# A change to a kernel

A Trainium2 kernel in raw Bass. Each change is traced through the code before it is run; then its result is given, and at the end why.

## The inputs

From the reference program:

~~~python
kernel_name = 'mk_gnn_resnorm_d4_gnn_r64_6b2bac'
~~~

The reference program's inputs, by name, type and shape:

~~~text
x: float32 [128, 768]
src: int32 [2048]
dst: int32 [2048]
edge_attr_32: float32 [2048, 32]
edge_type_3: int32 [2048]
node_type_6: int32 [128]
L0_gnn_W1: float32 [768, 6144]
L0_gnn_a_src1: float32 [8, 768]
L0_gnn_a_dst1: float32 [8, 768]
L0_gnn_b1: float32 [6144]
L0_gnn_W2: float32 [6144, 768]
L0_gnn_a_src2: float32 [1, 768]
L0_gnn_a_dst2: float32 [1, 768]
L0_gnn_b2: float32 [768]
L1_gnn_W_type: float32 [6, 768, 768]
L1_gnn_b_type: float32 [6, 768]
L1_gnn_msg_W1: float32 [1536, 768]
L1_gnn_msg_b1: float32 [768]
L1_gnn_msg_W2: float32 [768, 768]
L1_gnn_msg_b2: float32 [768]
L1_gnn_edge_W1: float32 [32, 192]
L1_gnn_edge_b1: float32 [192]
L1_gnn_edge_W2: float32 [192, 1]
L1_gnn_edge_b2: float32 [1]
L1_gnn_agg_W1: float32 [768, 768]
L1_gnn_agg_b1: float32 [768]
L1_gnn_agg_W2: float32 [768, 768]
L1_gnn_agg_b2: float32 [768]
L1_gnn_out_W: float32 [768, 768]
L1_gnn_out_b: float32 [768]
L1_gnn_ln_g: float32 [768]
L1_gnn_ln_b: float32 [768]
L2_gnn_W1: float32 [768, 2048]
L2_gnn_a1_src: float32 [4, 512]
L2_gnn_a1_dst: float32 [4, 512]
L2_gnn_b1: float32 [2048]
L2_gnn_W2: float32 [2048, 768]
L2_gnn_a2_src: float32 [1, 768]
L2_gnn_a2_dst: float32 [1, 768]
L2_gnn_b2: float32 [768]
L3_gnn_W1: float32 [3, 768, 768]
L3_gnn_q1: float32 [768, 4]
L3_gnn_k1: float32 [768, 4]
L3_gnn_b1: float32 [768]
L3_gnn_W2: float32 [3, 768, 768]
L3_gnn_q2: float32 [768, 1]
L3_gnn_k2: float32 [768, 1]
L3_gnn_b2: float32 [768]
~~~

## The kernel

This version passes the check below. Parts that the changes do not touch are left out, as marked.

~~~python
from contextlib import ExitStack
import concourse.bass as bass
from concourse import mybir
F32 = mybir.dt.float32
F32R = mybir.dt.float32r
BF16 = mybir.dt.bfloat16
I32 = mybir.dt.int32
U32 = mybir.dt.uint32
ALU = mybir.AluOpType
ACT = mybir.ActivationFunctionType
P = 128
D = 768
KT = D // P
HALF = D // 2
E = 2048
ET = E // P
EA = 32
H4 = D // 4
TYPES = 6
REL = 3
H0 = 8
H2 = 4
# ... lines 23 to 25 left out
SLOPE = 0.2
EPS = 1e-5
TINY = 1e-16
BIG = 1e30
RAW = 4
SPLIT = 4
AHEAD = 3
CHUNK = 3 * D
def build(nc, io, out):
    ctx = ExitStack()
    with ctx:
        def sb(name, shape, dt=F32):
            return ctx.enter_context(nc.sbuf_tensor(name, shape, dt))
        def ps(name):
            return ctx.enter_context(nc.psum_tensor(name, [P, 2, 512], F32))
        def sem(name):
            return ctx.enter_context(nc.semaphore(name))
        chunks = []
        def tiles(w):
            return w.rearrange("(k p) n -> p k n", p=P)
        def add(view):
            chunks.append(view)
            return len(chunks) - 1
# ... lines 49 to 84 left out
        N = len(chunks)
# ... lines 86 to 93 left out
        X = sb("X", [P, D])
        Hs = sb("Hs", [P, 2, D])
        tmp = sb("tmp", [P, 3, D])
        G = sb("G", [P, 6, D])
        bias = sb("bias", [P, 6, D])
        ident = sb("ident", [P, P])
        ones = sb("ones", [P, P])
        iota = sb("iota", [P, REL * P], I32)
        iotap = sb("iotap", [P, 1], I32)
        cnt3 = sb("cnt3", [P, REL, P])
        far3 = sb("far3", [P, REL, P])
        cnt = sb("cnt", [P, P])
        far = sb("far", [P, P])
        att = sb("att", [P, 4, P])
        biasT = sb("biasT", [P, 64])
        idx = sb("idx", [P, 3, ET], I32)
        nty = sb("nty", [P, 1], I32)
        idf = sb("idf", [P, 2, ET])
        typ = sb("typ", [P, TYPES], U32)
        tyo = sb("tyo", [TYPES, P])
        ew = sb("ew", [P, ET])
        ewhl = sb("ewhl", [P, ET, 2], F32R)
        sew = sb("sew", [P, 1])
        eb2 = sb("eb2", [P, 1])
        alph = sb("alph", [P, 2])
# ... lines 119 to 122 left out
        mv = sb("mv", [P, 4])
        neghalf = sb("neghalf", [P, 1])
        ohk = bias[:, 0:4, :].rearrange("p a b -> p (a b)").bitcast(BF16).rearrange("p (t n) -> p t n", t=ET)
        ohd = bias[:, 4:6, :].rearrange("p a b -> p (a b)")[:, 0:ET * P // 2].bitcast(BF16).rearrange("p (t n) -> p t n", t=ET)
        rows = G[:, :, :].rearrange("p a b -> p (a b)").bitcast(I32)
        rowT = [rows[:, j * E:(j + 1) * E].rearrange("p (m t) -> p t m", t=ET) for j in range(2)]
        ea = tmp[:, 0, 0:ET * (EA + 1)].rearrange("p (t c) -> p t c", t=ET)
        eaT = tmp[0:EA + 1, 1:3, :].rearrange("p a b -> p (a b)")[:, 0:8 * P]
        eW1 = Hs[0:EA + 1, 0, 0:H4]
        eW2 = Hs[:, 0, H4:2 * H4]
        bst = Hs[0:64, 0, 2 * H4:2 * H4 + P]
        tyr = Hs[0:TYPES, 0, 2 * H4 + P:2 * H4 + 2 * P].bitcast(I32)
        bty = G[0:TYPES, 0, :]
        junk = tmp[:, 2, :]
        diag, sc, wt, wtT = (att[:, j, :] for j in range(4))
        HP, AC, TP, SB = (ps(name) for name in ("HP", "AC", "TP", "SB"))
        def two(pair):
            return pair[:, :, 0:HALF]
        def cols(buf):
            return buf.rearrange("p (h n) -> p h n", h=2)
        def half(buf, h):
            return buf[:, h * HALF:(h + 1) * HALF]
# ... lines 145 to 148 left out
        used = sem("used")
        made = {}
        def ev(name):
            if name not in made:
                made[name] = sem(name)
            return made[name]
        G0, G0F, G2, G2F = 0, H0, H0 + 1, H0 + 1 + H2
        NG = G2F + 1
        def width(g):
            return C2 if G2 <= g < G2F else D
        def inner(g):
            return g if g <= G0F else g - 1
        def arow(g):
            s = 0 if g < G0F else (2 if g % 2 == 0 else 4)
            return [G[:, s + j, 0:width(g)] for j in range(2)]
        def hbuf(g):
            return Hs[:, g % 2, 0:width(g)]
        def elbuf(g, j):
            return el[:, 2 * (g % 2) + j, 0:width(g)]
        def shape_of(n):
            _, k, c = chunks[n].shape
            return k, c
        def cut(n):
            k, c = shape_of(n)
            return (k - 1) * c
        def w_of(buf, n):
            k, c = shape_of(n)
            return buf[:, n % SPLIT, 0:k * c].rearrange("p (k c) -> p k c", k=k)
        block = ctx.enter_context(nc.Block())
        BIAS_SLOT = {"L0_gnn_b2": 0, "L1_gnn_msg_b1": 1, "L1_gnn_msg_b2": 2, "L1_gnn_agg_b1": 3,
                     "L1_gnn_agg_b2": 4, "L1_gnn_out_b": 5, "L1_gnn_ln_g": 2, "L1_gnn_ln_b": 0,
                     "L2_gnn_b2": 1, "L3_gnn_b2": 4, "L3_gnn_b1": 3}
        def bc(v):
            return v.partition_broadcast(P)
        @block.sync
        def _(sp):
            def chunk(n):
                if n >= RAW:
                    sp.wait_ge(lo_dve, n - RAW + 1)
                    sp.wait_ge(lo_pool, n - RAW + 1)
                k, c = shape_of(n)
                sp.dma_start(raw[:, n % RAW, 0:k * c].rearrange("p (k c) -> p k c", k=k), chunks[n])\
                  .then_inc(raw_landed[n % RAW], 16)
            def load_bias(name):
                sp.dma_start(bias[:, BIAS_SLOT[name], :], bc(io[name])).then_inc(ev("ld_" + name), 16)
            def load_arow(g, a, b):
                src, dst = arow(g)
                sp.dma_start(src, bc(a)).then_inc(ev(f"arow{g}"), 16)
                sp.dma_start(dst, bc(b)).then_inc(ev(f"arow{g}"), 16)
            sp.dma_start(X[:, :], io["x"]).then_inc(ev("ld_x"), 16)
            for n in range(N):
                chunk(n)
                if n == L0W1[1, 1]:
                    sp.wait_ge(ev("counted"), 1)
                    load_bias("L0_gnn_b2")
                if n == L0W2[6, 0]:
                    sp.wait_ge(ev("abc"), H0)
                    load_arow(G0F, io["L0_gnn_a_src2"][0], io["L0_gnn_a_dst2"][0])
                if n == L0W2[7, 1]:
                    sp.wait_ge(ev("dots"), H0)
                    sp.dma_start(bty, io["L1_gnn_b_type"]).then_inc(ev("ld_bty"), 16)
                    for name in ("msg_b1", "msg_b2", "agg_b1", "agg_b2", "out_b"):
                        load_bias("L1_gnn_" + name)
                    sp.wait_ge(ev("x_biased"), 1)
                    load_bias("L1_gnn_ln_b")
                if n == L1T[2, 0]:
                    sp.wait_ge(ev("dots"), G0F + 1)
                    sp.wait_ge(ev("type_bias"), 1)
                    sp.dma_start(rows[:, 0:E], bc(io["src"])).then_inc(ev("rows"), 16)
                    sp.dma_start(rows[:, E:2 * E], bc(io["dst"])).then_inc(ev("rows"), 16)
                if n == L1D["out_W", 0]:
                    sp.wait_ge(ev("ts_src"), 2 * 4)
                    load_bias("L1_gnn_ln_g")
                if n == L2W1[0, 0]:
                    sp.wait_ge(ev("oh_made"), ET)
                    for g in (G2, G2 + 1):
                        load_arow(g, io["L2_gnn_a1_src"][g - G2], io["L2_gnn_a1_dst"][g - G2])
                    sp.wait_ge(ev("ts_src"), 2 * 4)
                    load_bias("L2_gnn_b2")
                    load_bias("L3_gnn_b2")
                if n == L2W1[2, 1]:
                    sp.wait_ge(ev("dots"), G2 + 1)
                    g = G2 + 2
                    load_arow(g, io["L2_gnn_a1_src"][g - G2], io["L2_gnn_a1_dst"][g - G2])
                if n == L2W1[3, 1]:
                    sp.wait_ge(ev("dots"), G2 + 2)
                    g = G2 + 3
                    load_arow(g, io["L2_gnn_a1_src"][g - G2], io["L2_gnn_a1_dst"][g - G2])
                if n == L2W2[2, 0]:
                    sp.wait_ge(ev("dots"), G2 + 3)
                    load_arow(G2F, io["L2_gnn_a2_src"][0], io["L2_gnn_a2_dst"][0])
                    load_bias("L3_gnn_b1")
            sp.wait_ge(ev("dots"), NG)
            sp.dma_start(G[:, 4, :], bc(io["L3_gnn_q2"].rearrange("d a -> (d a)"))).then_inc(ev("qk2"), 16)
            sp.dma_start(G[:, 5, :], bc(io["L3_gnn_k2"].rearrange("d a -> (d a)"))).then_inc(ev("qk2"), 16)
            sp.wait_ge(ev("normed"), 2)
            sp.dma_start(out, X[:, :]).then_inc(ev("stored"), 16)
            sp.wait_ge(ev("stored"), 16)
        @block.tensor
        def _(pe):
            def wait_chunk(n):
                pe.wait_ge(hi_ready, n + 1)
                pe.wait_ge(lo_dve, n + 1)
                pe.wait_ge(lo_pool, n + 1)
            def dense(outs, left, n, kts, start, stop):
                wait_chunk(n)
                k, c = shape_of(n)
                hi, lo = w_of(whi, n), w_of(wlo, n)
                for o, (a, b) in outs:
                    for j, kt in enumerate(kts):
                        for m, (x, w) in enumerate(((left(0, kt), hi), (left(0, kt), lo), (left(1, kt), hi))):
                            last = pe.matmul(o, x, w[:, j, a:b], start=start and j == 0 and m == 0,
                                             stop=stop and j == k - 1 and m == 2)
                last.then_inc(used, 1)
            def left_x(i, kt):
                return xT[:, i, kt * P:(kt + 1) * P]
            def halves(pair):
                return [(pair[:, h, 0:HALF], (h * HALF, (h + 1) * HALF)) for h in range(2)]
            def product(pair, ns):
                for a, n in enumerate(ns):
                    dense(halves(pair), left_x, n, range(3 * a, 3 * a + 3), a == 0, a == 1)
            def transposes(k, src):
                for h in range(2):
                    if k == 0:
                        pe.wait_ge(ev("ld_x"), 16)
                    else:
                        pe.wait_ge(ev("ts_src"), 2 * (k - 1) + h + 1)
                    for j in range(3):
                        c = (3 * h + j) * P
                        last = pe.transpose(TP[:, h, j * P:(j + 1) * P], src[:, c:c + P], ident[:, :])
                    last.then_inc(ev("ts_out"), 1)
            def xt_ready(k):
                pe.wait_ge(ev("ts_hi"), 2 * k + 2)
                pe.wait_ge(ev("ts_lo"), 2 * k + 2)
            def w1(g, a, n):
                if a == 0 and g > 0:
                    pe.wait_ge(ev("h_out"), g)
                o = halves(HP) if width(g) == D else [(HP[:, 0, :], (0, C2))]
                dense(o, left_x, n, range(3 * a, 3 * a + 3), a == 0, a == 1)
            def spread(g):
                pe.wait_ge(ev("diag"), g + 1)
                pe.matmul(SB[:, 0, 0:P], ones[:, :], diag, start=True, stop=True).then_inc(ev("spread"), 1)
            def turn(g):
                pe.wait_ge(ev("weights"), g + 1)
                pe.transpose(SB[:, 1, 0:P], wt, ident[:, :]).then_inc(ev("turned"), 1)
            def aggregate_T(g):
                pe.wait_ge(ev("turned_out"), g + 1)
                if inner(g) > 0:
                    pe.wait_ge(ev("z"), inner(g))
                for k in range(width(g) // P):
                    last = pe.matmul(TP[:, k // 3, (k % 3) * P:(k % 3 + 1) * P],
                                     hbuf(g)[:, k * P:(k + 1) * P], wtT, start=True, stop=True)
                last.then_inc(ev("summed"), 1)
            def w2(g, a, n, first, final):
                if a == 0:
                    pe.wait_ge(ev("el_hi"), inner(g) + 1)
                    pe.wait_ge(ev("el_lo"), inner(g) + 1)
                k, _ = shape_of(n)
                def left(i, kt):
                    return elbuf(g, i)[:, kt * P:(kt + 1) * P]
                dense(halves(AC), left, n, range(k * a, k * a + k), first and a == 0, final and a == 1)
            def gat(g0, heads, W1, W2):
                for i in range(heads + 2):
                    g = g0 + i
                    if i < heads:
                        w1(g, 0, W1[i, 0])
                    if 1 <= i <= heads:
                        spread(g - 1)
                    if i < heads:
                        w1(g, 1, W1[i, 1])
                    if 1 <= i <= heads:
                        turn(g - 1)
                    if i >= 2:
                        w2(g - 2, 0, W2[i - 2, 0], i == 2, i == heads + 1)
                    if 1 <= i <= heads:
                        aggregate_T(g - 1)
                    if i >= 2:
                        w2(g - 2, 1, W2[i - 2, 1], i == 2, i == heads + 1)
                g = g0 + heads
                spread(g)
                turn(g)
                pe.wait_ge(ev("turned_out"), g + 1)
                for h in range(2):
                    pe.matmul(HP[:, h, 0:HALF], wtT, half(hbuf(g), h), start=True, stop=True)\
                      .then_inc(ev("summed_h"), 1)
            pe.wait_ge(ev("consts"), 5)
            transposes(0, X)
            pe.wait_ge(ev("onehots"), 2)
            for t in range(ET):
                last = pe.matmul(HP[:, 0, 0:REL * P], ohd[:, t, :], ohk[:, t, :], start=t == 0, stop=t == ET - 1)
            last.then_inc(ev("counted"), 1)
            pe.wait_ge(ev("ld_edge"), 16 * 7)
            pe.transpose(TP[:, 1, HALF:HALF + 64], bst, ident[0:64, 0:64]).then_inc(ev("bst"), 1)
            pe.wait_ge(ev("ea_ones"), 1)
            for q in range(2):
                if q:
                    pe.wait_ge(ev("ea_out"), 1)
                for j in range(8):
                    last = pe.transpose(SB[0:EA + 1, j // 4, (j % 4) * P:(j % 4 + 1) * P], ea[:, 8 * q + j, :], ident[:, :])
                last.then_inc(ev("ea_T"), 1)
                pe.wait_ge(ev("ea_out"), q + 1)
                for j in range(4):
                    n = 4 * q + j
                    if n == 0:
                        pe.wait_ge(ev("cnt_out"), 1)
                    if n >= 2:
                        pe.wait_ge(ev("ew_dot"), n - 1)
                    for m in range(2):
                        last = pe.matmul(HP[:, n % 2, m * H4:(m + 1) * H4], eaT[:, (2 * j + m) * P:(2 * j + m + 1) * P],
                                         eW1, start=True, stop=True)
                    last.then_inc(ev("edge_hidden"), 1)
            pe.wait_ge(ev("ew_dot"), ET // 2)
            xt_ready(0)
            gat(G0, H0, L0W1, L0W2)
            pe.wait_ge(ev("ld_bty"), 16)
            pe.wait_ge(ev("tyo"), 1)
            for h in range(2):
                last = pe.matmul(AC[:, h, 0:HALF], tyo[:, :], half(bty, h), start=True, stop=True)
# ... lines 367 to 454 left out
        def _(act):
            at = [0]
            def split_to(n):
                while at[0] <= min(n, N - 1):
                    m = at[0]
                    act.wait_ge(raw_landed[m % RAW], 16 * (m // RAW + 1))
                    if m >= SPLIT:
                        act.wait_ge(used, m - SPLIT + 1)
                    k, c = shape_of(m)
                    act.activation(whi[:, m % SPLIT, 0:k * c], raw[:, m % RAW, 0:k * c], ACT.Copy).then_inc(hi_ready, 1)
                    at[0] += 1
            def ts_hi(k, func=ACT.Copy):
                for h in range(2):
                    act.wait_ge(ev("ts_out"), 2 * k + h + 1)
                    act.activation(half(xT[:, 0, :], h), TP[:, h, 0:HALF], func).then_inc(ev("ts_hi"), 1)
            def expo(g):
                act.wait_ge(ev("lowest"), g + 1)
                act.activation(wt, sc, ACT.Exp, bias=red[:, 0:1], scale=-1.0).then_inc(ev("exped"), 1)
            def turned_out(g):
                act.wait_ge(ev("turned"), g + 1)
                act.activation(wtT, SB[:, 1, 0:P], ACT.Copy).then_inc(ev("turned_out"), 1)
            def h_out(g, n):
                act.wait_ge(used, n + 1)
                if inner(g) >= 2:
                    act.wait_ge(ev("summed"), inner(g) - 1)
                src = AC if g in (G0F, G2F) else HP
                o, i = (cols(hbuf(g)), two(src)) if width(g) == D else (hbuf(g), src[:, 0, :])
                act.activation(o, i, ACT.Copy).then_inc(ev("h_out"), 1)
            def elu_exp(g):
                act.wait_ge(ev("zmin"), inner(g) + 1)
                c = width(g)
                act.activation(tmp[:, 1, 0:c], tmp[:, 1, 0:c], ACT.Exp).then_inc(ev("elu_exp"), 1)
            def el_hi(g):
                act.wait_ge(ev("elu"), inner(g) + 1)
                act.activation(elbuf(g, 0), tmp[:, 0, 0:width(g)], ACT.Copy).then_inc(ev("el_hi"), 1)
            def gat(g0, heads, W1, W2):
                n = W1[0, 0]
                for i in range(heads + 2):
                    g = g0 + i
                    if i < heads:
                        n = W1[i, 0]
                        split_to(n + AHEAD)
                    if 1 <= i <= heads:
                        expo(g - 1)
                    if i < heads:
                        n = W1[i, 1]
                        split_to(n + AHEAD)
                    if 1 <= i <= heads:
                        turned_out(g - 1)
                    if i < heads:
                        h_out(g, n)
                    if i >= 2:
                        n = W2[i - 2, 0]
                        split_to(n + AHEAD)
                        n = W2[i - 2, 1]
                        split_to(n + AHEAD)
                    if 1 <= i <= heads:
                        elu_exp(g - 1)
                        el_hi(g - 1)
                g = g0 + heads
                h_out(g, n)
                expo(g)
                turned_out(g)
                split_to(n + 1 + AHEAD)
            for j, name in enumerate(("dst", "src", "edge_type_3")):
                act.dma_start(idx[:, j, :], io[name].rearrange("(p t) -> p t", t=ET)).then_inc(ev("ld_idx"), 16)
            act.dma_start(nty[:, :], io["node_type_6"].rearrange("(p a) -> p a", a=1)).then_inc(ev("ld_idx"), 16)
            act.dma_start(tyr, io["node_type_6"].partition_broadcast(TYPES)).then_inc(ev("ld_idx"), 16)
            act.dma_start(ea[:, :, 0:EA], io["edge_attr_32"].rearrange("(p t) c -> p t c", t=ET)).then_inc(ev("ld_edge"), 16)
            act.dma_start(eW1[0:EA, :], io["L1_gnn_edge_W1"]).then_inc(ev("ld_edge"), 16)
            act.dma_start(eW1[EA:EA + 1, :], io["L1_gnn_edge_b1"].rearrange("(a n) -> a n", a=1)).then_inc(ev("ld_edge"), 16)
            act.dma_start(eW2, bc(io["L1_gnn_edge_W2"].rearrange("n a -> (n a)"))).then_inc(ev("ld_edge"), 16)
            act.dma_start(eb2[:, :], bc(io["L1_gnn_edge_b2"])).then_inc(ev("ld_edge"), 16)
            act.dma_start(bst[0:H0 * KT, :], io["L0_gnn_b1"].rearrange("(a n) -> a n", n=P)).then_inc(ev("ld_edge"), 16)
            act.dma_start(bst[H0 * KT:64, :], io["L2_gnn_b1"].rearrange("(a n) -> a n", n=P)).then_inc(ev("ld_edge"), 16)
            for j, name in enumerate(("L0_gnn_a_src1", "L0_gnn_a_dst1")):
                for q in range(4):
                    act.dma_start(G[32 * q:32 * q + 1, 2 + 2 * j:4 + 2 * j, :], io[name][2 * q:2 * q + 2, :])\
                       .then_inc(ev("ld_rows"), 16)
            act.dma_start(qk[:, :, 0:H3], tiles(io["L3_gnn_q1"])).then_inc(ev("ld_qk"), 16)
            act.dma_start(qk[:, :, H3:2 * H3], tiles(io["L3_gnn_k1"])).then_inc(ev("ld_qk"), 16)
            ts_hi(0)
            split_to(0)
            act.wait_ge(ev("bst"), 1)
            act.activation(biasT[:, :], TP[:, 1, HALF:HALF + 64], ACT.Copy).then_inc(ev("biasT"), 1)
            for q in range(2):
                act.wait_ge(ev("ea_T"), q + 1)
                if q:
                    act.wait_ge(ev("edge_hidden"), 4)
                act.activation(eaT.rearrange("p (a n) -> p a n", a=2), SB[0:EA + 1, :, :], ACT.Copy).then_inc(ev("ea_out"), 1)
                split_to(q + 1)
            act.wait_ge(ev("ew_dot"), ET // 2)
            act.wait_ge(ev("eb2_neg"), 1)
            act.activation(ew[:, :], ew[:, :], ACT.Exp, bias=eb2[:, 0:1], scale=-1.0).then_inc(ev("ew_exp"), 1)
            gat(G0, H0, L0W1, L0W2)
            ts_hi(1)
            for t in range(TYPES):
                for a in range(2):
                    split_to(L1T[t, a] + AHEAD)
                if t == 0:
                    act.wait_ge(ev("ew_done"), 1)
                    act.activation(ewhl[:, :, 0], ew[:, :], ACT.Copy).then_inc(ev("ew_hi"), 1)
            ts_hi(2)
            for a in range(2):
                split_to(L1M[a] + AHEAD)
            act.wait_ge(used, L1M[1] + 1)
            act.activation(cols(pq[:, 0, :]), two(HP), ACT.Copy).then_inc(ev("pq_hi"), 1)
            for a in range(2, 4):
                split_to(L1M[a] + AHEAD)
            act.wait_ge(ev("q_sum"), 1)
            act.activation(pq[:, 2, :], tmp[:, 2, :], ACT.Copy).then_inc(ev("pq_hi"), 1)
            for t in range(ET):
                act.wait_ge(ev("gathered"), t + 1)
# ... lines 568 to 572 left out
                if t >= 2:
                    act.wait_ge(ev("scattered"), t - 1)
                act.activation(el[:, 2 * (t % 2), :], tmp[:, t % 2, :], ACT.Copy).then_inc(ev("r_hi"), 1)
                if t % 4 == 3:
                    split_to(L1M[3] + 1 + min(t // 4, AHEAD))
# ... lines 578 to 586 left out
            for layer in (1, 2):
                if layer == 2:
                    act.wait_ge(ev("zmin"), inner(NG))
                    act.activation(tmp[:, 1, :], tmp[:, 1, :], ACT.Exp).then_inc(ev("elu_exp"), 1)
                    ts_hi(9)
                for r in range(REL):
# ... lines 593 to 595 left out
                    if layer == 1 and r == 0:
                        act.wait_ge(ev("dots"), NG)
                    act.activation(cols(G[:, r, :]), two((HP, SB)[r % 2]), ACT.Copy).then_inc(ev("xr_out"), 1)
                    if layer == 1:
# ... lines 600 to 603 left out
                for hd in range(H3 if layer == 1 else 1):
# ... lines 605 to 609 left out
                    if hd:
                        act.wait_ge(ev("summed3"), hd)
                    act.activation(Hs[:, 0, 0:REL * P], SB[:, 1, 0:REL * P], ACT.Copy).then_inc(ev("turned3_out"), 1)
        @block.vector
        def _(dve):
            at = [0]
            count = {}
            def done(ins, name, by=1):
                count[name] = count.get(name, 0) + by
                ins.then_inc(ev(name), by)
                dve.wait_ge(ev(name), count[name])
            def step(ins):
                done(ins, "vector_step")
            def split_to(n):
                while at[0] <= min(n, N - 1):
                    m = at[0]
                    dve.wait_ge(hi_ready, m + 1)
                    c = cut(m)
                    dve.tensor_tensor(wlo[:, m % SPLIT, 0:c], raw[:, m % RAW, 0:c],
                                      whi[:, m % SPLIT, 0:c].bitcast(F32), ALU.subtract).then_inc(lo_dve, 1)
                    at[0] += 1
            def ts_lo(k, relu=False):
                for h in range(2):
                    dve.wait_ge(ev("ts_hi"), 2 * k + h + 1)
                    hi = half(xT[:, 0, :], h).bitcast(F32)
                    if relu:
                        ins = dve.scalar_tensor_tensor(half(xT[:, 1, :], h), TP[:, h, 0:HALF], 0.0, hi, ALU.max, ALU.subtract)
                    else:
                        ins = dve.tensor_tensor(half(xT[:, 1, :], h), TP[:, h, 0:HALF], hi, ALU.subtract)
                    ins.then_inc(ev("ts_lo"), 1)
            def dots(g):
                dve.wait_ge(ev("h_out"), g + 1)
                if g < G0F:
                    dve.wait_ge(ev("abc"), g + 1)
                else:
                    dve.wait_ge(ev(f"arow{g}"), 32)
                c = width(g)
                for j in range(2):
                    ins = dve.tensor_tensor_reduce(junk[:, 0:c], hbuf(g), arow(g)[j], 1.0, 0.0, ALU.mult, ALU.add,
                                                   alph[:, j:j + 1])
                    if j:
                        done(ins, "dots")
                    else:
                        step(ins)
                if g:
                    dve.wait_ge(ev("spread"), g)
                dve.tensor_scalar(diag, ident[:, :], alph[:, 0:1], None, ALU.mult).then_inc(ev("diag"), 1)
            def scores(g):
                dve.wait_ge(ev("spread"), g + 1)
                step(dve.tensor_scalar(sc, SB[:, 0, 0:P], -1.0, alph[:, 1:2], ALU.mult, ALU.subtract))
                step(dve.scalar_tensor_tensor(sc, sc, SLOPE, sc, ALU.mult, ALU.min))
                done(dve.tensor_tensor_reduce(sc, sc, far[:, :], 1.0, 3e38, ALU.add, ALU.min, red[:, 0:1]), "lowest")
            def weights(g):
                dve.wait_ge(ev("exped"), g + 1)
                step(dve.tensor_tensor_reduce(wt, wt, cnt[:, :], 1.0, 0.0, ALU.mult, ALU.add, red[:, 1:2]))
                if g >= G2:
                    step(dve.tensor_scalar(red[:, 1:2], red[:, 1:2], TINY, None, ALU.add))
                step(dve.reciprocal(red[:, 1:2], red[:, 1:2]))
                done(dve.tensor_scalar(wt, wt, red[:, 1:2], None, ALU.mult), "weights")
            def elu_in(g):
                dve.wait_ge(ev("summed"), inner(g) + 1)
                c = width(g)
                for b in range(2):
                    k0, k1 = 3 * b, min(3 * b + 3, c // P)
                    first = (g * KT if g < G0F else H0 * KT + (g - G2) * (C2 // P)) + k0
                    m = k1 - k0
                    ins = dve.tensor_tensor(tmp[:, 0, k0 * P:k1 * P].rearrange("p (k n) -> p k n", k=m),
                                            TP[:, b, 0:m * P].rearrange("p (k n) -> p k n", k=m),
                                            biasT[:, first:first + m].unsqueeze(2).broadcast_to((P, m, P)), ALU.add)
                    if b:
                        done(ins, "z")
                    else:
                        step(ins)
                done(dve.tensor_scalar(tmp[:, 1, 0:c], tmp[:, 0, 0:c], 0.0, None, ALU.min), "zmin")
            def elu_end(g):
                dve.wait_ge(ev("elu_exp"), inner(g) + 1)
                c = width(g)
                done(dve.scalar_tensor_tensor(tmp[:, 0, 0:c], tmp[:, 1, 0:c], -1.0, tmp[:, 0, 0:c], ALU.add, ALU.max), "elu")
                dve.wait_ge(ev("el_hi"), inner(g) + 1)
                done(dve.tensor_tensor(elbuf(g, 1), tmp[:, 0, 0:c], elbuf(g, 0).bitcast(F32), ALU.subtract), "el_lo")
            def stats(k, src):
                for h in range(2):
                    step(dve.bn_stats(st[:, h, :], half(src, h)))
                step(dve.bn_aggr(mv[:, 0:2], st[:, :, :].rearrange("p a b -> p (a b)")))
                done(dve.tensor_scalar(mv[:, 2:3], mv[:, 1:2], EPS, None, ALU.add), "variance")
                dve.wait_ge(ev("rstd"), k + 1)
            def norm_x(k, last=False):
                stats(k, X[:, :])
                for h in range(2):
                    ins = dve.tensor_scalar(half(X[:, :], h), half(X[:, :], h), mv[:, 0:1], mv[:, 3:4], ALU.subtract, ALU.mult)
                    if last:
                        done(ins, "normed")
                    else:
                        done(ins, "ts_src")
            def gat(g0, heads, W1, W2, b2, ts, f):
                n = W1[0, 0]
                for i in range(heads + 2):
                    g = g0 + i
                    if i < heads:
                        n = W1[i, 0]
                        split_to(n + AHEAD)
                    if 1 <= i <= heads:
                        scores(g - 1)
                    if i < heads:
                        n = W1[i, 1]
                        split_to(n + AHEAD)
                    if 1 <= i <= heads:
                        weights(g - 1)
                    if i >= 2:
                        n = W2[i - 2, 0]
                        split_to(n + AHEAD)
                    if i < heads:
                        dots(g)
                    if 1 <= i <= heads:
                        elu_in(g - 1)
                    if i >= 2:
                        n = W2[i - 2, 1]
                        split_to(n + AHEAD)
                    if 1 <= i <= heads:
                        elu_end(g - 1)
                    if i == 2:
                        add_bias(b2, ts)
                g = g0 + heads
                dots(g)
                scores(g)
                weights(g)
                split_to(n + 1 + AHEAD)
                residual(f)
            def add_bias(name, ts):
                dve.wait_ge(ev("ld_" + name), 16)
                dve.wait_ge(ev("ts_out"), 2 * ts + 2)
                done(dve.tensor_tensor(X[:, :], X[:, :], bias[:, BIAS_SLOT[name], :], ALU.add), "x_biased")
            def residual(f):
                for h in range(2):
                    dve.wait_ge(ev("summed_h"), 2 * f + h + 1)
                    step(dve.tensor_tensor(half(X[:, :], h), HP[:, h, 0:HALF], half(X[:, :], h), ALU.add))
            dve.memset(ea[:, :, EA], 1.0).then_inc(ev("ea_ones"), 1)
            ts_lo(0)
            dve.wait_ge(ev("consts"), 5)
            dve.wait_ge(ev("ld_idx"), 16 * 5)
            step(dve.tensor_copy(idf[:, 0, :], idx[:, 0, :]))
            step(dve.scalar_tensor_tensor(idf[:, 1, :], idx[:, 2, :], float(P), idx[:, 1, :], ALU.mult, ALU.add))
            for j, (o, m) in enumerate(((ohd, P), (ohk, REL * P))):
                dve.tensor_tensor(o, iota[:, 0:m].unsqueeze(1).broadcast_to((P, ET, m)),
                                  idf[:, j, :].unsqueeze(2).broadcast_to((P, ET, m)), ALU.is_equal).then_inc(ev("onehots"), 1)
                split_to(j)
            step(dve.tensor_scalar(typ[:, :], iota[:, 0:TYPES], nty[:, 0:1], None, ALU.is_equal))
            done(dve.tensor_scalar(tyo[:, :], tyr, iotap[0:TYPES, 0:1], None, ALU.is_equal), "tyo")
            dve.wait_ge(ev("counted"), 1)
            done(dve.tensor_copy(cnt3[:, :, :].rearrange("p r n -> p (r n)"), HP[:, 0, 0:REL * P]), "cnt_out")
            step(dve.tensor_scalar(far3[:, :, :], cnt3[:, :, :], 0.5, BIG, ALU.is_lt, ALU.mult))
            step(dve.tensor_tensor(cnt[:, :], ident[:, :], cnt3[:, 0, :], ALU.add))
            for r in range(1, REL):
                step(dve.tensor_tensor(cnt[:, :], cnt[:, :], cnt3[:, r, :], ALU.add))
            step(dve.tensor_scalar(far[:, :], cnt[:, :], 0.5, BIG, ALU.is_lt, ALU.mult))
            dve.wait_ge(ev("ld_edge"), 16 * 7)
            done(dve.tensor_scalar(eb2[:, :], eb2[:, :], -1.0, None, ALU.mult), "eb2_neg")
            for n in range(ET // 2):
                dve.wait_ge(ev("edge_hidden"), n + 1)
                for m in range(2):
                    ins = dve.scalar_tensor_tensor(tmp[:, 2, HALF:HALF + H4], HP[:, n % 2, m * H4:(m + 1) * H4], 0.0, eW2,
                                                   ALU.max, ALU.mult, accum_out=ew[:, 2 * n + m:2 * n + m + 1])
                    if m:
                        done(ins, "ew_dot")
                    else:
                        step(ins)
            dve.wait_ge(ev("ew_exp"), 1)
            step(dve.tensor_scalar(ew[:, :], ew[:, :], 1.0, None, ALU.add))
            done(dve.reciprocal(ew[:, :], ew[:, :]), "ew_done")
            dve.wait_ge(ev("biasT"), 1)
            gat(G0, H0, L0W1, L0W2, "L0_gnn_b2", 0, 0)
            norm_x(0)
            ts_lo(1)
            for name in ("out_b", "ln_b"):
                b = bias[:, BIAS_SLOT["L1_gnn_" + name], :]
# ... lines 785 to 801 left out
            dve.wait_ge(ev("pq_hi"), 1)
            dve.tensor_tensor(cols(pq[:, 1, :]), two(HP), cols(pq[:, 0, :].bitcast(F32)), ALU.subtract).then_inc(ev("pq_lo"), 1)
            dve.wait_ge(ev("ts_out"), 6)
            dve.wait_ge(ev("ld_L1_gnn_agg_b2"), 16)
# ... lines 806 to 811 left out
            dve.wait_ge(ev("pq_hi"), 2)
            dve.tensor_tensor(pq[:, 3, :], tmp[:, 2, :], pq[:, 2, :].bitcast(F32), ALU.subtract).then_inc(ev("pq_lo"), 1)
            def edge_onehots(t):
                if t >= 2:
                    dve.wait_ge(ev("gathered"), t - 1)
                if t >= 4:
                    dve.wait_ge(ev("scattered"), t - 3)
                for j, row in enumerate((rowT[0], rowT[1])):
                    dve.tensor_scalar(oh[:, t % 2, j, :], row[:, t, :], iotap[:, 0:1], None, ALU.is_equal)
                dve.tensor_scalar(ohe[:, t % 4, :], iota[:, 0:P], idf[:, 0, t:t + 1], None, ALU.is_equal).then_inc(ev("oh_made"), 1)
            for j in range(2):
                dve.wait_ge(ev("rows"), 32)
# ... lines 824 to 888 left out
                    def by_rel(buf):
                        return buf.rearrange("p (r n) -> p r n", r=REL)
                    def spread_rel(c):
                        return qkn[:, c, :].unsqueeze(2).broadcast_to((P, REL, P))
# ... lines 893 to 923 left out
            def split_to(n):
                while at[0] <= min(n, N - 1):
                    m = at[0]
                    pool.wait_ge(hi_ready, m + 1)
                    k, c = shape_of(m)
                    a = cut(m)
                    pool.tensor_tensor(wlo[:, m % SPLIT, a:k * c], raw[:, m % RAW, a:k * c],
                                       whi[:, m % SPLIT, a:k * c].bitcast(F32), ALU.subtract).then_inc(lo_pool, 1)
                    at[0] += 1
# ... lines 933 to 943 left out
            def power(k):
                pool.wait_ge(ev("variance"), k + 1)
                pool.tensor_tensor(mv[:, 3:4], mv[:, 2:3], neghalf[:, :], ALU.pow).then_inc(ev("rstd"), 1)
            def gat(g0, heads, W1, W2):
                n = W1[0, 0]
                for i in range(heads + 2):
                    for k in range(2):
                        if i < heads:
                            n = W1[i, k]
                            split_to(n + AHEAD)
                    for k in range(2):
                        if i >= 2:
                            n = W2[i - 2, k]
                            split_to(n + AHEAD)
                    if g0 == G0 and i + 1 < heads:
                        spread_vectors(i + 1)
# ... lines 960 to 983 left out
INPUTS = ["x", "src", "dst", "edge_attr_32", "edge_type_3", "node_type_6",
# ... lines 985 to 990 left out
def kernel(**inputs):
# ... lines 992 to 995 left out
    arrays, io = {}, {}
    for name in INPUTS:
        a = np.ascontiguousarray(inputs[name])
        arrays[name + "_dram"] = a
        io[name] = nc.dram_tensor(name + "_dram", a.shape, mybir.dt.from_np(a.dtype), kind="ExternalInput").ap()
    out = nc.dram_tensor("out_dram", (P, D), F32, kind="ExternalOutput").ap()
# ... lines 1002 to 1005 left out
~~~

## The check

Each version is built for the chip and then run in the instruction-level simulator with its race detector on. The run must end, and the outputs must be finite and agree with the reference within bounds. A version can fail by a data race, a semaphore race, a deadlock, NaN or inf, wrong values, a read of memory that it has not written, or a refusal by the build. The simulator fills memory that was never written with NaN and refuses most reads of bytes that still belong to an earlier tile.

## Change 1, to the kernel above

~~~diff
--- before.py
+++ after.py
@@ -126,12 +126,13 @@
         ohd = bias[:, 4:6, :].rearrange("p a b -> p (a b)")[:, 0:ET * P // 2].bitcast(BF16).rearrange("p (t n) -> p t n", t=ET)
         rows = G[:, :, :].rearrange("p a b -> p (a b)").bitcast(I32)
         rowT = [rows[:, j * E:(j + 1) * E].rearrange("p (m t) -> p t m", t=ET) for j in range(2)]
-        ea = tmp[:, 0, 0:ET * (EA + 1)].rearrange("p (t c) -> p t c", t=ET)
-        eaT = tmp[0:EA + 1, 1:3, :].rearrange("p a b -> p (a b)")[:, 0:8 * P]
-        eW1 = Hs[0:EA + 1, 0, 0:H4]
-        eW2 = Hs[:, 0, H4:2 * H4]
-        bst = Hs[0:64, 0, 2 * H4:2 * H4 + P]
-        tyr = Hs[0:TYPES, 0, 2 * H4 + P:2 * H4 + 2 * P].bitcast(I32)
+        ea = bias[:, 1, 0:ET * (EA + 1)].rearrange("p (t c) -> p t c", t=ET)
+        eaT = bias[0:EA + 1, 2:4, :].rearrange("p a b -> p (a b)")[:, 0:8 * P]
+        ejunk = bias[:, 4, 0:H4]
+        eW1 = bias[0:EA + 1, 5, D - 2 * H4:D - H4]
+        eW2 = bias[:, 5, D - H4:D]
+        bst = Hs[0:64, 0, 0:P]
+        tyr = Hs[0:TYPES, 1, 0:P].bitcast(I32)
         bty = G[0:TYPES, 0, :]
         junk = tmp[:, 2, :]
         diag, sc, wt, wtT = (att[:, j, :] for j in range(4))
@@ -200,6 +201,7 @@
                 chunk(n)
                 if n == L0W1[1, 1]:
                     sp.wait_ge(ev("counted"), 1)
+                    sp.dma_start(ea[:, :, 0:EA], io["edge_attr_32"].rearrange("(p t) c -> p t c", t=ET)).then_inc(ev("ld_ea"), 16)
                     load_bias("L0_gnn_b2")
                 if n == L0W2[6, 0]:
                     sp.wait_ge(ev("abc"), H0)
@@ -300,6 +302,8 @@
                                      hbuf(g)[:, k * P:(k + 1) * P], wtT, start=True, stop=True)
                 last.then_inc(ev("summed"), 1)
             def w2(g, a, n, first, final):
+                if a == 0 and g == 0:
+                    pe.wait_ge(ev("ew_dot"), ET // 2)
                 if a == 0:
                     pe.wait_ge(ev("el_hi"), inner(g) + 1)
                     pe.wait_ge(ev("el_lo"), inner(g) + 1)
@@ -313,17 +317,20 @@
                     if i < heads:
                         w1(g, 0, W1[i, 0])
                     if 1 <= i <= heads:
-                        spread(g - 1)
+                        turn(g - 1)
                     if i < heads:
                         w1(g, 1, W1[i, 1])
                     if 1 <= i <= heads:
-                        turn(g - 1)
+                        aggregate_T(g - 1)
+                    if g == 0:
+                        count_edges()
+                    if g == 1:
+                        edge_hidden()
                     if i >= 2:
                         w2(g - 2, 0, W2[i - 2, 0], i == 2, i == heads + 1)
-                    if 1 <= i <= heads:
-                        aggregate_T(g - 1)
-                    if i >= 2:
                         w2(g - 2, 1, W2[i - 2, 1], i == 2, i == heads + 1)
+                    if i < heads:
+                        spread(g)
                 g = g0 + heads
                 spread(g)
                 turn(g)
@@ -331,33 +338,36 @@
                 for h in range(2):
                     pe.matmul(HP[:, h, 0:HALF], wtT, half(hbuf(g), h), start=True, stop=True)\
                       .then_inc(ev("summed_h"), 1)
+            def count_edges():
+                pe.wait_ge(ev("onehots"), 3)
+                for t in range(ET):
+                    last = pe.matmul(AC[:, 0, 0:REL * P], ohd[:, t, :], ohk[:, t, :], start=t == 0, stop=t == ET - 1)
+                last.then_inc(ev("counted"), 1)
+            def edge_hidden():
+                pe.wait_ge(ev("ea_ones"), 1)
+                pe.wait_ge(ev("ld_ea"), 16)
+                pe.wait_ge(ev("turned_out"), 1)
+                pe.wait_ge(ev("scored"), 1)
+                pe.wait_ge(ev("cnt_out"), 1)
+                for q in range(2):
+                    if q:
+                        pe.wait_ge(ev("ea_out"), 1)
+                    for j in range(8):
+                        last = pe.transpose(SB[0:EA + 1, j // 4, (j % 4) * P:(j % 4 + 1) * P], ea[:, 8 * q + j, :], ident[:, :])
+                    last.then_inc(ev("ea_T"), 1)
+                    pe.wait_ge(ev("ea_out"), q + 1)
+                    for j in range(4):
+                        n = 4 * q + j
+                        if n >= 2:
+                            pe.wait_ge(ev("ew_dot"), n - 1)
+                        for m in range(2):
+                            last = pe.matmul(AC[:, n % 2, m * H4:(m + 1) * H4], eaT[:, (2 * j + m) * P:(2 * j + m + 1) * P],
+                                             eW1, start=True, stop=True)
+                        last.then_inc(ev("edge_hidden"), 1)
             pe.wait_ge(ev("consts"), 5)
             transposes(0, X)
-            pe.wait_ge(ev("onehots"), 2)
-            for t in range(ET):
-                last = pe.matmul(HP[:, 0, 0:REL * P], ohd[:, t, :], ohk[:, t, :], start=t == 0, stop=t == ET - 1)
-            last.then_inc(ev("counted"), 1)
-            pe.wait_ge(ev("ld_edge"), 16 * 7)
-            pe.transpose(TP[:, 1, HALF:HALF + 64], bst, ident[0:64, 0:64]).then_inc(ev("bst"), 1)
-            pe.wait_ge(ev("ea_ones"), 1)
-            for q in range(2):
-                if q:
-                    pe.wait_ge(ev("ea_out"), 1)
-                for j in range(8):
-                    last = pe.transpose(SB[0:EA + 1, j // 4, (j % 4) * P:(j % 4 + 1) * P], ea[:, 8 * q + j, :], ident[:, :])
-                last.then_inc(ev("ea_T"), 1)
-                pe.wait_ge(ev("ea_out"), q + 1)
-                for j in range(4):
-                    n = 4 * q + j
-                    if n == 0:
-                        pe.wait_ge(ev("cnt_out"), 1)
-                    if n >= 2:
-                        pe.wait_ge(ev("ew_dot"), n - 1)
-                    for m in range(2):
-                        last = pe.matmul(HP[:, n % 2, m * H4:(m + 1) * H4], eaT[:, (2 * j + m) * P:(2 * j + m + 1) * P],
-                                         eW1, start=True, stop=True)
-                    last.then_inc(ev("edge_hidden"), 1)
-            pe.wait_ge(ev("ew_dot"), ET // 2)
+            pe.wait_ge(ev("ld_edge"), 16 * 6)
+            pe.transpose(SB[:, 1, 0:64], bst, ident[0:64, 0:64]).then_inc(ev("bst"), 1)
             xt_ready(0)
             gat(G0, H0, L0W1, L0W2)
             pe.wait_ge(ev("ld_bty"), 16)
@@ -475,6 +485,8 @@
                 act.activation(wtT, SB[:, 1, 0:P], ACT.Copy).then_inc(ev("turned_out"), 1)
             def h_out(g, n):
                 act.wait_ge(used, n + 1)
+                if g == 1:
+                    act.wait_ge(ev("tyo"), 1)
                 if inner(g) >= 2:
                     act.wait_ge(ev("summed"), inner(g) - 1)
                 src = AC if g in (G0F, G2F) else HP
@@ -491,26 +503,29 @@
                 n = W1[0, 0]
                 for i in range(heads + 2):
                     g = g0 + i
+                    if 1 <= i <= heads:
+                        expo(g - 1)
                     if i < heads:
                         n = W1[i, 0]
                         split_to(n + AHEAD)
                     if 1 <= i <= heads:
-                        expo(g - 1)
+                        turned_out(g - 1)
                     if i < heads:
                         n = W1[i, 1]
                         split_to(n + AHEAD)
+                        h_out(g, n)
                     if 1 <= i <= heads:
-                        turned_out(g - 1)
-                    if i < heads:
-                        h_out(g, n)
+                        elu_exp(g - 1)
                     if i >= 2:
                         n = W2[i - 2, 0]
                         split_to(n + AHEAD)
+                    if 1 <= i <= heads:
+                        el_hi(g - 1)
+                    if g == 1:
+                        edge_weights()
+                    if i >= 2:
                         n = W2[i - 2, 1]
                         split_to(n + AHEAD)
-                    if 1 <= i <= heads:
-                        elu_exp(g - 1)
-                        el_hi(g - 1)
                 g = g0 + heads
                 h_out(g, n)
                 expo(g)
@@ -520,7 +535,6 @@
                 act.dma_start(idx[:, j, :], io[name].rearrange("(p t) -> p t", t=ET)).then_inc(ev("ld_idx"), 16)
             act.dma_start(nty[:, :], io["node_type_6"].rearrange("(p a) -> p a", a=1)).then_inc(ev("ld_idx"), 16)
             act.dma_start(tyr, io["node_type_6"].partition_broadcast(TYPES)).then_inc(ev("ld_idx"), 16)
-            act.dma_start(ea[:, :, 0:EA], io["edge_attr_32"].rearrange("(p t) c -> p t c", t=ET)).then_inc(ev("ld_edge"), 16)
             act.dma_start(eW1[0:EA, :], io["L1_gnn_edge_W1"]).then_inc(ev("ld_edge"), 16)
             act.dma_start(eW1[EA:EA + 1, :], io["L1_gnn_edge_b1"].rearrange("(a n) -> a n", a=1)).then_inc(ev("ld_edge"), 16)
             act.dma_start(eW2, bc(io["L1_gnn_edge_W2"].rearrange("n a -> (n a)"))).then_inc(ev("ld_edge"), 16)
@@ -533,19 +547,18 @@
                        .then_inc(ev("ld_rows"), 16)
             act.dma_start(qk[:, :, 0:H3], tiles(io["L3_gnn_q1"])).then_inc(ev("ld_qk"), 16)
             act.dma_start(qk[:, :, H3:2 * H3], tiles(io["L3_gnn_k1"])).then_inc(ev("ld_qk"), 16)
+            def edge_weights():
+                for q in range(2):
+                    act.wait_ge(ev("ea_T"), q + 1)
+                    if q:
+                        act.wait_ge(ev("edge_hidden"), 4)
+                    act.activation(eaT.rearrange("p (a n) -> p a n", a=2), SB[0:EA + 1, :, :], ACT.Copy).then_inc(ev("ea_out"), 1)
+                act.wait_ge(ev("ew_dot"), ET // 2)
+                act.wait_ge(ev("eb2_neg"), 1)
+                act.activation(ew[:, :], ew[:, :], ACT.Exp, bias=eb2[:, 0:1], scale=-1.0).then_inc(ev("ew_exp"), 1)
             ts_hi(0)
-            split_to(0)
             act.wait_ge(ev("bst"), 1)
-            act.activation(biasT[:, :], TP[:, 1, HALF:HALF + 64], ACT.Copy).then_inc(ev("biasT"), 1)
-            for q in range(2):
-                act.wait_ge(ev("ea_T"), q + 1)
-                if q:
-                    act.wait_ge(ev("edge_hidden"), 4)
-                act.activation(eaT.rearrange("p (a n) -> p a n", a=2), SB[0:EA + 1, :, :], ACT.Copy).then_inc(ev("ea_out"), 1)
-                split_to(q + 1)
-            act.wait_ge(ev("ew_dot"), ET // 2)
-            act.wait_ge(ev("eb2_neg"), 1)
-            act.activation(ew[:, :], ew[:, :], ACT.Exp, bias=eb2[:, 0:1], scale=-1.0).then_inc(ev("ew_exp"), 1)
+            act.activation(biasT[:, :], SB[:, 1, 0:64], ACT.Copy).then_inc(ev("biasT"), 1)
             gat(G0, H0, L0W1, L0W2)
             ts_hi(1)
             for t in range(TYPES):
@@ -656,7 +669,7 @@
                 dve.tensor_scalar(diag, ident[:, :], alph[:, 0:1], None, ALU.mult).then_inc(ev("diag"), 1)
             def scores(g):
                 dve.wait_ge(ev("spread"), g + 1)
-                step(dve.tensor_scalar(sc, SB[:, 0, 0:P], -1.0, alph[:, 1:2], ALU.mult, ALU.subtract))
+                done(dve.tensor_scalar(sc, SB[:, 0, 0:P], -1.0, alph[:, 1:2], ALU.mult, ALU.subtract), "scored")
                 step(dve.scalar_tensor_tensor(sc, sc, SLOPE, sc, ALU.mult, ALU.min))
                 done(dve.tensor_tensor_reduce(sc, sc, far[:, :], 1.0, 3e38, ALU.add, ALU.min, red[:, 0:1]), "lowest")
             def weights(g):
@@ -705,28 +718,30 @@
                 n = W1[0, 0]
                 for i in range(heads + 2):
                     g = g0 + i
-                    if i < heads:
-                        n = W1[i, 0]
-                        split_to(n + AHEAD)
-                    if 1 <= i <= heads:
-                        scores(g - 1)
-                    if i < heads:
-                        n = W1[i, 1]
-                        split_to(n + AHEAD)
                     if 1 <= i <= heads:
                         weights(g - 1)
+                    for k in range(2):
+                        if i < heads:
+                            n = W1[i, k]
+                            split_to(n + AHEAD)
+                    if g == 0:
+                        edge_counts()
+                    if 1 <= i <= heads:
+                        elu_in(g - 1)
+                    if i < heads:
+                        dots(g)
                     if i >= 2:
                         n = W2[i - 2, 0]
                         split_to(n + AHEAD)
-                    if i < heads:
-                        dots(g)
                     if 1 <= i <= heads:
-                        elu_in(g - 1)
+                        elu_end(g - 1)
                     if i >= 2:
                         n = W2[i - 2, 1]
                         split_to(n + AHEAD)
-                    if 1 <= i <= heads:
-                        elu_end(g - 1)
+                    if g == 1:
+                        edge_weights()
+                    if i < heads:
+                        scores(g)
                     if i == 2:
                         add_bias(b2, ts)
                 g = g0 + heads
@@ -743,39 +758,46 @@
                 for h in range(2):
                     dve.wait_ge(ev("summed_h"), 2 * f + h + 1)
                     step(dve.tensor_tensor(half(X[:, :], h), HP[:, h, 0:HALF], half(X[:, :], h), ALU.add))
-            dve.memset(ea[:, :, EA], 1.0).then_inc(ev("ea_ones"), 1)
-            ts_lo(0)
+            def edge_counts():
+                dve.wait_ge(ev("counted"), 1)
+                dve.memset(ea[:, :, EA], 1.0).then_inc(ev("ea_ones"), 1)
+                done(dve.tensor_copy(cnt3[:, :, :].rearrange("p r n -> p (r n)"), AC[:, 0, 0:REL * P]), "cnt_out")
+                step(dve.tensor_scalar(far3[:, :, :], cnt3[:, :, :], 0.5, BIG, ALU.is_lt, ALU.mult))
+                step(dve.tensor_tensor(cnt[:, :], ident[:, :], cnt3[:, 0, :], ALU.add))
+                for r in range(1, REL):
+                    step(dve.tensor_tensor(cnt[:, :], cnt[:, :], cnt3[:, r, :], ALU.add))
+                step(dve.tensor_scalar(far[:, :], cnt[:, :], 0.5, BIG, ALU.is_lt, ALU.mult))
+            def edge_weights():
+                for n in range(ET // 2):
+                    dve.wait_ge(ev("edge_hidden"), n + 1)
+                    for m in range(2):
+                        ins = dve.scalar_tensor_tensor(ejunk, AC[:, n % 2, m * H4:(m + 1) * H4], 0.0, eW2,
+                                                       ALU.max, ALU.mult, accum_out=ew[:, 2 * n + m:2 * n + m + 1])
+                        if m:
+                            done(ins, "ew_dot")
+                        else:
+                            step(ins)
+                dve.wait_ge(ev("ew_exp"), 1)
+                step(dve.tensor_scalar(ew[:, :], ew[:, :], 1.0, None, ALU.add))
+                done(dve.reciprocal(ew[:, :], ew[:, :]), "ew_done")
             dve.wait_ge(ev("consts"), 5)
             dve.wait_ge(ev("ld_idx"), 16 * 5)
             step(dve.tensor_copy(idf[:, 0, :], idx[:, 0, :]))
             step(dve.scalar_tensor_tensor(idf[:, 1, :], idx[:, 2, :], float(P), idx[:, 1, :], ALU.mult, ALU.add))
-            for j, (o, m) in enumerate(((ohd, P), (ohk, REL * P))):
-                dve.tensor_tensor(o, iota[:, 0:m].unsqueeze(1).broadcast_to((P, ET, m)),
-                                  idf[:, j, :].unsqueeze(2).broadcast_to((P, ET, m)), ALU.is_equal).then_inc(ev("onehots"), 1)
-                split_to(j)
+            def onehots(o, m, j, t0, t1):
+                n = t1 - t0
+                dve.tensor_tensor(o[:, t0:t1, :], iota[:, 0:m].unsqueeze(1).broadcast_to((P, n, m)),
+                                  idf[:, j, t0:t1].unsqueeze(2).broadcast_to((P, n, m)), ALU.is_equal).then_inc(ev("onehots"), 1)
+            onehots(ohd, P, 0, 0, ET)
+            onehots(ohk, REL * P, 1, 0, ET // 2)
+            ts_lo(0)
+            split_to(0)
+            onehots(ohk, REL * P, 1, ET // 2, ET)
+            split_to(1)
             step(dve.tensor_scalar(typ[:, :], iota[:, 0:TYPES], nty[:, 0:1], None, ALU.is_equal))
             done(dve.tensor_scalar(tyo[:, :], tyr, iotap[0:TYPES, 0:1], None, ALU.is_equal), "tyo")
-            dve.wait_ge(ev("counted"), 1)
-            done(dve.tensor_copy(cnt3[:, :, :].rearrange("p r n -> p (r n)"), HP[:, 0, 0:REL * P]), "cnt_out")
-            step(dve.tensor_scalar(far3[:, :, :], cnt3[:, :, :], 0.5, BIG, ALU.is_lt, ALU.mult))
-            step(dve.tensor_tensor(cnt[:, :], ident[:, :], cnt3[:, 0, :], ALU.add))
-            for r in range(1, REL):
-                step(dve.tensor_tensor(cnt[:, :], cnt[:, :], cnt3[:, r, :], ALU.add))
-            step(dve.tensor_scalar(far[:, :], cnt[:, :], 0.5, BIG, ALU.is_lt, ALU.mult))
-            dve.wait_ge(ev("ld_edge"), 16 * 7)
+            dve.wait_ge(ev("ld_edge"), 16 * 6)
             done(dve.tensor_scalar(eb2[:, :], eb2[:, :], -1.0, None, ALU.mult), "eb2_neg")
-            for n in range(ET // 2):
-                dve.wait_ge(ev("edge_hidden"), n + 1)
-                for m in range(2):
-                    ins = dve.scalar_tensor_tensor(tmp[:, 2, HALF:HALF + H4], HP[:, n % 2, m * H4:(m + 1) * H4], 0.0, eW2,
-                                                   ALU.max, ALU.mult, accum_out=ew[:, 2 * n + m:2 * n + m + 1])
-                    if m:
-                        done(ins, "ew_dot")
-                    else:
-                        step(ins)
-            dve.wait_ge(ev("ew_exp"), 1)
-            step(dve.tensor_scalar(ew[:, :], ew[:, :], 1.0, None, ALU.add))
-            done(dve.reciprocal(ew[:, :], ew[:, :]), "ew_done")
             dve.wait_ge(ev("biasT"), 1)
             gat(G0, H0, L0W1, L0W2, "L0_gnn_b2", 0, 0)
             norm_x(0)
~~~

### Trace

**Step 1. Hunks in order.**
- Views: `ea`, `eaT`, `ejunk`, `eW1`, `eW2` move into `bias` slots 1 to 5. `bst` goes to `Hs[:,0,0:P]`, `tyr` to `Hs[:,1,0:P]`.
- SP: the `ea` load moves behind `counted`, with new semaphore `ld_ea`.
- PE: `w2` of head 0 waits for `ew_dot`. `gat` is reordered. `count_edges` and `edge_hidden` use AC, and `bst` is turned into SB bank 1.
- ACT: `h_out(1)` waits `tyo`; `gat` is reordered; `edge_weights` runs at g == 1; `ld_edge` has six loads.
- DVE: semaphore `scored`; `gat` is reordered; `edge_counts` and `edge_weights` become functions; `ohk` is made in two halves.

**Step 2. Do the new views overlap live bytes in `bias`?** `ohk` needs 16*384 bf16 = 3072 words, exactly slots 0 to 3. `ohd` needs 1024 words: slot 4 and slot 5 columns 0:256. `eW1` is slot 5 384:576 and `eW2` is 576:768, so their early loads miss `ohd`. `ea` (528 words, slot 1), `eaT` (slots 2 and 3, 1024 words) and `ejunk` (slot 4) cover one-hot bytes. The `ea` DMA follows `sp.wait_ge(ev("counted"), 1)`, and `counted` sits on the last matmul of `count_edges`; matmuls complete in program order, so all one-hot reads are over. The `ea_ones` memset follows DVE's own `counted` wait and writes column 32 only, beside DMA columns 0:32. `eaT` and `ejunk` writes come later still, behind `ea_T` and `edge_hidden`.

**Step 3. Are those views dead when the L1 biases land?** SP writes slots 1 to 5 after `dots` >= 8. `dots(7)` follows DVE's `edge_weights`, whose eighth `edge_hidden` wait covers every PE read of `ea`, `eaT` and `eW1`, and ACT's `eaT` writes precede those reads. `L0_gnn_b2` takes slot 0, which no new view uses.

**Step 4. `Hs` and load counts.** `bst` is read before `bst` increments; ACT waits for it before `h_out(0)` overwrites `Hs[:,0]`. `tyr` is read by `tyo`, and `h_out(1)` waits `tyo`. `ld_edge` is now eW1 twice, eW2, eb2, bst twice: 6, and both waits say 16*6. `ld_idx` still has 5. `ld_ea` has one DMA and a wait of 16.

**Step 5. Does the start close a cycle?** The chunk table is left out; the PE order gives L0 indices W1[0]=0,1; W1[1]=2,3; W1[2]=4,5; W2[0]=6,7, up to W2[7]=30,31. SP issues chunks 0 to 3, then waits `counted`. ACT: `ts_hi(0)`, `bst`, `split_to(3)`, then `split_to(4)` blocks for chunk 4. DVE: two one-hot instructions, `ts_lo(0)`, `split_to(0)`, the third one-hot, `split_to(1)`, `tyo`, `eb2_neg`, `biasT`, then `split_to(4)`. PE needs chunks 0 and 1 with `lo_dve` 2, and `onehots` 3: all available before either block. So `counted` fires, SP issues chunk 4, and `edge_counts` goes on. `dots(0)` then needs `h_out` 1 and `abc` 1; `spread(0)` and `scores(0)` follow. (`spread_vectors` is left out; only its `abc` is assumed to follow the earlier heads' `dots`.)

**Step 6. Trip i = 1.** ACT: `expo(0)`, split 5, `turned_out(0)`, split 6, `h_out(1)`, `elu_exp(0)`, `el_hi(0)`, `edge_weights`. DVE: `weights(0)`, splits 5 and 6, `elu_in(0)`, `dots(1)`, `elu_end(0)`, `edge_weights`, `scores(1)`. PE: `w1(1,0)`, `turn(0)`, `w1(1,1)`, `aggregate_T(0)`, `edge_hidden`, `spread(1)`. Split 6 needs `used` 3, which `w1(1,0)` gives before `turn`. `h_out(1)` needs `used` 4. `edge_hidden` waits `ea_out`, which needs only `elu`, fed by `summed` 1 already issued. No circle.

**Step 7. PSUM in `edge_hidden`.** Its transposes write both SB banks. Bank 0 was last read by `scores(0)`: `scored` waited. Bank 1 was last read by `turned_out(0)`: waited. AC bank 0 held counts: `cnt_out` waited. For n = 2, `ew_dot` >= 1; for n = 7, `ew_dot` >= 6, which frees bank 1 after n = 5. `eaT` for q = 1 waits `edge_hidden` 4. `spread(1)` follows `ea_out` 2. `w2(0,0)` overwrites AC after `ew_dot` 8, so no DVE read meets a PE write in a bank.

**Step 8. Trip i = 2 for a cycle.** ACT: `expo(1)`, split 7 (`used` 4), `turned_out(1)`, split 8 (`used` 5), `h_out(2)` (`used` 6, `summed` 1), `elu_exp(1)`, split 9 (`used` 6), `el_hi(1)`, split 10 (`used` 7). Chunk 6 is `w2(0,0)`, needing `el_hi` 1, `el_lo` 1, `ew_dot` 8: done in trip 1. DVE's split 9 comes before `elu_end(1)`, and ACT's split 9 comes after `elu_exp(1)`, whose `zmin` DVE gave earlier. `scores(2)` waits `spread(2)`, behind chunk 7. It runs through.

**Step 9. Reuse after the reorder.** Could `el_hi(2)` at i = 3 overwrite `el` under `w2(0,1)`? `h_out(3)` before it waits `used` 10, beyond chunk 7. At i = 8, `elu_exp(7)` waits for `aggregate_T(7)`, issued after `w2(5,1)`, chunk 27. `diag` is rewritten after `spread` >= g. `wt` is rewritten by `expo(g)` after `turned_out(g-1)` waited on the transpose. `sc` and `red` are rewritten after `weights` waited `exped`. `alph[:,1]` is read by `scores(g)` before `dots(g+1)`.

**Step 10. The last trips and layer 2.** At i = 8, split 32 needs chunk 28, `w2(6,0)`, fed by trip 7. SP's stop after chunk 31 needs `dots` 8, done at i = 7. Tail: `spread(8)` needs `diag` 9 from `dots(8)`, which needs `h_out(8)` from `used` 32. In layer 2 (base b) SP stops after b+5 for `dots(9)`; ACT needs b+6 only at i = 1. It stops after b+9 for `dots(10)`; b+10 is needed at i = 2. It stops after b+12 for `dots(11)`; b+13 comes at i = 3. All precede. The g == 0 and g == 1 hooks do not fire there, since G2 = 9.

**Step 11. Initialised data and operands.** `ea` column 32 and columns 0:32 are both awaited before the transposes. `eW1` rows 0:33 come from two loads. `biasT` reads SB bank 1 columns 0:64, just written. `cnt` and `far` precede `scores(0)` on DVE with completed steps. All moved operands lie in SBUF or in PSUM read by ACT or DVE, as the Trainium skill's PSUM page allows.

**Step 12. Weighing.** No fault emerged. The riskiest access is the late `ea` DMA onto `ohk` bytes, closed by `sp.wait_ge(ev("counted"), 1)`; next is the AC sharing, closed by the `ew_dot` wait in `w2`. The left-out lines of the pool and PE remain a small doubt. The forecast is a pass.

Verdict before the run: it passes the check (chance of passing: 88 in 100).

### Result

The version passed the check.

## Why change 1 passed

A near version failed with a data race:

~~~text
RaceCondition: Single-core race (core 0)
WRITE(Hs) without proper synchronization with prior op READ(Hs) which is DVE instruction #11, but this WRITE is only synchronized with DVE instructions through #9.
Prior Instruction I-3347 : DVE TensorScalarPtr wait:S[vector_step]>=3 out=[dt.float32@tyo_set:[[128, 6], [1, 128]]] in=[dt.int32@Hs_set+128:[[1536, 6], [1, 128]], dt.int32@iotap_set:[[1, 6], [1, 1]]] op0=AluOpType.is_equal reverse0=False op1=AluOpType.bypass reverse1=False apply_transpose=False is_tensor_scalar_addr=False is_scalar_tensor_tensor=False is_tensor_tensor_scan=False negate_second_output=False  update:S[tyo]++1
[cut]
~~~

From that version to this one:

~~~diff
--- before.py
+++ after.py
@@ -133,5 +133,5 @@
         eW2 = bias[:, 5, D - H4:D]
         bst = Hs[0:64, 0, 0:P]
-        tyr = Hs[0:TYPES, 0, P:2 * P].bitcast(I32)
+        tyr = Hs[0:TYPES, 1, 0:P].bitcast(I32)
         bty = G[0:TYPES, 0, :]
         junk = tmp[:, 2, :]
@@ -486,4 +486,6 @@
             def h_out(g, n):
                 act.wait_ge(used, n + 1)
+                if g == 1:
+                    act.wait_ge(ev("tyo"), 1)
                 if inner(g) >= 2:
                     act.wait_ge(ev("summed"), inner(g) - 1)
@@ -513,6 +515,4 @@
                         split_to(n + AHEAD)
                         h_out(g, n)
-                    if g == 1:
-                        edge_weights()
                     if 1 <= i <= heads:
                         elu_exp(g - 1)
@@ -522,4 +522,6 @@
                     if 1 <= i <= heads:
                         el_hi(g - 1)
+                    if g == 1:
+                        edge_weights()
                     if i >= 2:
                         n = W2[i - 2, 1]
~~~

The easiest place to break is the node-type scratch `tyr`, which lies inside `Hs`, the buffer that `h_out` overwrites. Rule, from the message and the code: a write on ACT must be ordered after a DVE read of the same bytes, here by a semaphore.

In the near version `tyr` was `Hs[0:TYPES, 0, P:2 * P]`. `h_out(0)` writes `Hs[:, 0, :]` and waits only `used` 2. Chunk 1 needs `lo_dve` 2, that is `split_to(1)`. The printed DVE order gives copy, scalar_tensor_tensor, `ohd`, half `ohk`, two `ts_lo`, `split_to(0)`, half `ohk`, `split_to(1)`: nine. `typ` is tenth and `tyo` eleventh. This agrees with the message's read #11 and "only synchronized with DVE instructions through #9". The message does not name the writer; it is likely `h_out(0)`.

Here `tyr` is in `Hs[0:TYPES, 1, 0:P]`, first overwritten by `h_out(1)`, which has `act.wait_ge(ev("tyo"), 1)`. `tyo` needs nothing from trip 1, so the wait closes no cycle. The third and fourth hunks mend a second fault that the message does not report. In the near version ACT's `edge_weights` ran before `elu_exp(0)` and waited `ea_T` 2. PE gives that only after `ew_dot` 2, and DVE's `edge_weights` stands behind `elu_end(0)`, which waits `elu_exp`: a circle.

Before the change, PE's `pe.wait_ge(ev("ew_dot"), ET // 2)` and ACT's own `act.wait_ge(ev("ew_dot"), ET // 2)`, both ahead of `gat`, protected the read: `ew_dot` follows `tyo` on DVE. Moving the edge work into `gat` took both from in front of `h_out(0)`.

On a chip. No chip run of this version is shown, and a pass in the simulator leaves that open.

The trace in hindsight. The forecast was right. Step 4 decided it in one line: "`tyr` is read by `tyo`, and `h_out(1)` waits `tyo`". It did not count how far `used` orders DVE, and step 12 ranked the `ea` load as riskiest instead. Step 6 is false in "`ea_out`, which needs only `elu`": `edge_weights` on ACT also waits `ea_T`, and its second trip `edge_hidden` 4; its conclusion of no circle stands. The recounted chunk indices, `used` values and buffer columns hold. Step 5 rested on the left-out `spread_vectors` for `abc` and on a chunk order inferred from PE; the pass settles both doubts in the simulator only.

To carry over. When work that used to finish before a loop moves into it, list the reads its removed wait had also ordered, and for scratch inside a loop's output buffer count which instruction of the reading engine the first overwrite is really ordered after.
